# A change to a kernel

A Trainium2 kernel in raw Bass. Each change is traced through the code before it is run; then its result is given, and at the end why.

## The inputs

From the reference program:

~~~python
kernel_name = 'mk_gnn_preln_d2_gnn_r32_8db48f'
~~~

The reference program's inputs, by name, type and shape:

~~~text
x: float32 [625, 512]
src: int32 [10000]
dst: int32 [10000]
edge_type_3: int32 [10000]
node_type_3: int32 [625]
L0_gnn_W_rel: float32 [3, 512, 512]
L0_gnn_b_rel: float32 [3, 512]
L0_gnn_W_self: float32 [3, 512, 512]
L0_gnn_b_self: float32 [3, 512]
L1_gnn_W_qkv: float32 [1536, 512]
L1_gnn_b_qkv: float32 [1536]
L1_gnn_W_ff: float32 [512, 512]
L1_gnn_b_ff: float32 [512]
~~~

## The kernel

This version passes the check below. Parts that the changes do not touch are left out, as marked.

~~~python
from contextlib import ExitStack
import concourse.bass as bass
from concourse import mybir
F32 = mybir.dt.float32
F32R = mybir.dt.float32r
F16 = mybir.dt.float16
F8 = mybir.dt.float8e4
U32 = mybir.dt.uint32
I32 = mybir.dt.int32
ALU = mybir.AluOpType
ACT = mybir.ActivationFunctionType
AX = mybir.AxisListType
P = 128
BIG = 1.0e30
EPS = 1e-5
EXACT16 = 2048
def gnn_kernel(nc, x_d, src_d, dst_d, etype_d, ntype_d, wrel_d, brel_d, wself_d, bself_d,
               wqkv_d, bqkv_d, wff_d, bff_d, out_d):
    N, D = x_d.shape
    E = src_d.shape[0]
    R = wrel_d.shape[0]
    T = wself_d.shape[0]
    DK = 64
    H = D // DK
    KD = D // P
    NT = -(-N // P)
    NP = NT * P
    LAST = N - (NT - 1) * P
    EVEN = LAST // 16 * 16
    EL = 125
    EC = E // EL
    WIN = 32
    NW = NP // WIN
    G, F = 5, 3
    PIPE_AT, PIPE_STEP = 6, 1
    HALF = NP // 2
    SORTED = NT + T - 1
    SP = SORTED * P
    KEYS = NT * R * WIN
    SCALE = float(DK) ** -0.5
    BG = 32
    BROWS = 2 * BG + R + T
    NS, NPR = 3, 6
    assert (N, D, E, R, T) == (625, 512, 10000, 3, 3) and EC * EL == E
    with ExitStack() as ctx:
        def sb(name, shape, dt):
            return ctx.enter_context(nc.sbuf_tensor(name, shape, dt))
        def sem(name):
            return ctx.enter_context(nc.semaphore(name))
        xs = sb("xs", [P, NT, D], F32)
        ident = sb("ident", [P, P], F32)
        ident16 = sb("ident16", [P, P], F16)
        bhl = sb("bhl", [BROWS, D], F32R)
        bv_rows = sb("bv_rows", [P, D], F32)
        bff_rows = sb("bff_rows", [P, D], F32)
        ybuf = sb("ybuf", [P, 2, D], F32)
        edges_i = sb("edges_i", [EC, 3, EL], I32)
        edge_keys = sb("edge_keys", [P, 2, 96], F32)
        ntype_i = sb("ntype_i", [NT, P], I32)
        ntype_f = sb("ntype_f", [NT, P], F32)
        type_mask = sb("type_mask", [P, NT, T], F32)
        mask6 = sb("mask6", [P, NT, BROWS], F16)
        sel6 = sb("sel6", [P, R, BROWS], F16)
        cnt6 = sb("cnt6", [BROWS, NP], F32R)
        bqkv_r = sb("bqkv_r", [3 * KD, P], F32)
        bqk = sb("bqk", [P, 2 * KD], F32)
        chunk_mm = sb("chunk_mm", [EC, 2], F32)
        win_iota = sb("win_iota", [NW, 2], F32)
        c_iota = sb("c_iota", [NW, 2, EC], F32)
        cover = ybuf[0:NW, 1, 0:3 * EC].rearrange("w (k c) -> w k c", k=3)
        win_c = sb("win_c", [NW, 4], F32)
        type_base = sb("type_base", [P, T + 1], F32)
        tile_off = sb("tile_off", [1, 2, 8], F32)
        tile_off_i = sb("tile_off_i", [1, 8], I32)
        place_u = sb("place_u", [P, NT], U32)
        bounds = sb("bounds", [1, 3, 32], I32)
        bounds_f = sb("bounds_f", [1, 4, 32], F32)
        stats = sb("stats", [P, NT, 6], F32)
        mv = sb("mv", [P, 2, NT, 2], F32)
        rstd = sb("rstd", [P, 2, NT, 2], F32)
        warm = sb("warm", [P, 2], F32)
        shift = sb("shift", [P, 2, NT], F32)
        eps_c = sb("eps_c", [P, 1], F32)
        mask_add = sb("mask_add", [P, NT, NP], F32)
        neg_max = sb("neg_max", [P, NT, H], F32)
        denom = sb("denom", [P, NT, H], F32)
        recip = sb("recip", [P, 2, H], F32)
        norm = sb("norm", [P, 2, H], F32)
        Z_BYTES = 2 * KD * NP * 4
        W_BYTES = 2 * KD * D * 4
        RAW_BYTES = KD * D * 4
        ctx.enter_context(nc.sbuf_tensor("arena", [P, 167936 // 4], F32))
        arena0 = nc.sbuf_base - 167936
        def place(name, offset, shape, dt):
            return nc.alloc_sbuf_tensor_at(name, shape, dt, offset=arena0 + offset)
        o_z1, o_z0 = 0, Z_BYTES
        o_w = 2 * Z_BYTES
        o_raw = o_w + 2 * W_BYTES
        o_r4 = o_raw + 2 * RAW_BYTES + 2048
        o_ss = o_r4 + 4 * 4 * D * 2 * 4
        hs = place("hs", o_z1, [P, SORTED, D], F32)
        w_self = place("w_self", o_w, [P, T * KD * D], F32)
        hsT = place("hsT", o_w + T * KD * D * 4, [P, 4, KD, P], F32)
        zT = [place("zT_even", o_z0, [P, 2, KD, NP], F32R), place("zT_odd", o_z1, [P, 2, KD, NP], F32R)]
        h2T = place("h2T", o_z1, [P, 2, KD, NP], F32R)
        w_hl = [place(f"w_hl{i}", o_w + i * W_BYTES, [P, 2, KD, D], F32R) for i in range(2)]
        raw = [place(f"raw{i}", o_raw + i * RAW_BYTES, [P, KD, D], F32) for i in range(2)]
        h16 = place("h16", o_r4, [P, 2, NT, D], F16)
        adjT = place("adjT", o_r4 + 10240, [P, NT, R, NP], F16)
        adjT_res = place("adjT_res", o_r4 + 29440, [P, NT, R, NP], F8)
        key_hot = place("key_hot", o_r4 + 39040, [P, 2, G, KEYS], F16)
        row_hot = place("row_hot", o_r4 + 48640, [P, 2, G, P], F16)
        further_key = place("further_key", o_r4 + 51200, [P, F, KEYS], F16)
        further_row = place("further_row", o_r4 + 54080, [P, F, P], F16)
        iota = place("iota", o_r4 + 54848, [P, KEYS], F16)
        picked = place("picked", o_r4 + 55808, [P, 2, NW * G], F32)
        pick = place("pick", o_r4 + 56640, [EC, NW, G], F32)
        pick_iota = place("pick_iota", o_r4 + 57088, [EC, NW, G], F32)
        tiles_i = place("tiles_i", o_r4 + 57536, [EC, 2, EL], I32)
        mcount = place("mcount", o_r4 + 39040, [P, 2, 512], F32)
        edges_f = place("edges_f", o_r4 + 58624, [EC, 3, EL], F32)
        below = place("below", o_r4 + 60160, [P, P], F32)
        ones = place("ones", o_r4 + 60672, [P, P], F32)
        tile_iota = place("tile_iota", o_r4 + 61184, [P, 8], F32)
        full = place("full", o_r4 + 61216, [P, NT], F32)
        above = place("above", o_r4 + 61248, [P, T, NT], F32)
        place_f = place("place_f", o_r4 + 61312, [P, NT, T], F32)
        place_n = place("place_n", o_r4 + 61376, [P, NT], F32)
        zero_rows = place("zero_rows", o_ss, [P, D], F32)
        mlog = place("mlog", o_r4 + 43136, [P, 2, 512], F32)
        self_sum = place("self_sum", o_ss, [P, NT, D], F32)
        in0 = place("in0", o_z0, [P, NT, D], F32)
        wqkvT = place("wqkvT", o_r4, [P, 2, KD, 3 * D], F32R)
        wffT = place("wffT", o_r4 + 49152, [P, 2, KD, D], F32R)
        q_st = place("q_st", o_z0, [P, H, NP], F32R)
        k_hi = place("k_hi", o_z0 + 20480, [P, H, NP], F32R)
        k_lo = place("k_lo", o_z0 + 40960, [P, H, NP], F32R)
        v_sb = place("v_sb", o_z0 + 61440, [P, NT, D], F32)
        qk_f = place("qk_f", o_ss, [P, 2, NP], F32)
        s_sb = place("s_sb", o_r4, [P, NS, NP], F32)
        p_sb = place("p_sb", o_r4 + 7680, [P, NPR, NP], F32)
        pT = place("pT", o_z1, [P, NT * H, P], F32)
        msg_f = place("msg_f", o_r4 + 23040, [P, KD, P], F32)
        r_sb = place("r_sb", o_r4 + 25088, [P, KD, P], F32)
        msgT = place("msgT", o_r4 + 27136, [P, 2, 2, KD, P], F32R)
        sorted_d = nc.dram_tensor("sorted_rows", [SP, D], F32, kind="Internal").ap()
        self_d = nc.dram_tensor("self_rows", [SP, D], F32, kind="Internal").ap()
        banks = ctx.enter_context(nc.psum_tensor("banks", [P, 8, 512], F32))
        s_fill = sem("s_fill")
        s_edges = sem("s_edges")
        s_nodes = sem("s_nodes")
        s_x = sem("s_x")
        s_bias = sem("s_bias")
        s_b0 = sem("s_b0")
        s_bhi = sem("s_bhi")
        s_blo = sem("s_blo")
        s_raw = [sem("s_raw0"), sem("s_raw1")]
        s_keys = sem("s_keys")
        s_prep = sem("s_prep")
        s_chain = sem("s_chain")
        s_dst = sem("s_dst")
        s_hot = sem("s_hot")
        s_slot = sem("s_slot")
        s_further = sem("s_further")
        s_taken = sem("s_taken")
        s_again = sem("s_again")
        s_stored = sem("s_stored")
        s_half = sem("s_half")
        s_adj = sem("s_adj")
        s_type = sem("s_type")
        s_place = sem("s_place")
        s_wself = [sem(f"s_wself{t}") for t in range(T)]
        s_zero = sem("s_zero")
        s_scat = sem("s_scat")
        s_hs = [sem("s_hs0"), sem("s_hs1")]
        s_pipe = sem("s_pipe")
        s_pcopy = sem("s_pcopy")
        s_kept = sem("s_kept")
        s_self = sem("s_self")
        s_var = sem("s_var")
        s_factor = sem("s_factor")
        s_std = sem("s_std")
        s_y0 = sem("s_y0")
        s_y = sem("s_y")
        s_h16hi = sem("s_h16hi")
        s_whi = sem("s_whi")
        s_wlo = sem("s_wlo")
        s_unit = sem("s_unit")
        s_uhi = sem("s_uhi")
        s_ufree = sem("s_ufree")
        s_gemm = sem("s_gemm")
        s_acc = sem("s_acc")
        s_mc = sem("s_mc")
        s_ln = sem("s_ln")
        s_h16lo = sem("s_h16lo")
        s_mask = sem("s_mask")
        s_qk = sem("s_qk")
        s_qhi = sem("s_qhi")
        s_kcp = sem("s_kcp")
        s_kcl = sem("s_kcl")
        s_kcd = sem("s_kcd")
        s_sc = sem("s_sc")
        s_smax = sem("s_smax")
        s_exp = sem("s_exp")
        s_tr = sem("s_tr")
        s_pta = sem("s_pta")
        s_ptd = sem("s_ptd")
        s_pv = sem("s_pv")
        s_norm = sem("s_norm")
        s_rb = sem("s_rb")
        s_rsb = sem("s_rsb")
        s_msg = sem("s_msg")
        s_mhi = sem("s_mhi")
        s_mlo = sem("s_mlo")
        s_ff = sem("s_ff")
        s_xb = sem("s_xb")
        s_fin = sem("s_fin")
        s_out = [sem("s_out0"), sem("s_out1")]
        side = {w: [] for w in range(NW)}
        first_half = [("cnt", 0, 0)] + [("z", 0, dt, 0) for dt in range(KD)]
        for n, u in enumerate(first_half):
            side[NW - len(first_half) + n].append(u)
        def z_units(r):
            return [("z", r, dt, half) for dt in range(KD) for half in range(2)]
        schedule = [u for u in [("cnt", 1, 0)] + z_units(0) + z_units(1) if u not in first_half]
        for it in range(NT):
            schedule += [("gemm", 0, it), ("m", it, 0), ("m", it, 1)]
        schedule += z_units(2)
        wt_units = [("wt", g, kt) for g in range(3) for kt in range(KD)]
        for it in range(NT):
            schedule += [("gemm", 1, it)] + wt_units[3 * it:3 * it + 3]
        schedule += [("wt", 3, 0), ("wt", 3, 1)]
        for it in range(NT):
            schedule += [("gemm", 2, it), ("sum", it)]
            if it >= 2:
                schedule.append(("h2T", it - 2, 0))
            schedule.append(("ln", it))
            if it == 0:
                schedule += [("wt", 3, 2), ("wt", 3, 3)]
        schedule += [("v", 0, 0), ("v", 1, 0), ("h2T", 3, 0), ("v", 2, 0), ("h2T", 4, 0), ("v", 3, 0), ("v", 4, 0)]
        schedule += [("k", a, half) for a in range(KD) for half in range(2)]
        schedule += [("q", a, half) for a in range(KD) for half in range(2)]
        ring = [u for w in range(NW) for u in side[w]] + [u for u in schedule if u[0] not in ("gemm", "sum", "ln")]
        number = {u: n for n, u in enumerate(ring)}
        def bank(u):
            return banks[:, 5 + number[u] % 3, :]
# ... lines 247 to 253 left out
        def pipe_bank(u):
            return banks[:, 2 + pipe_no[u] % 3, :]
# ... lines 256 to 258 left out
        def m_cols(part):
            return (0, 4 * P) if part == 0 else (4 * P, P)
        TURN, PV, RB, FF, FF_STEP = 3.2, 2.8, 10.8, 2.2, 0.3
# ... lines 262 to 276 left out
        KCOPY = [(a, hh) for a in range(KD) for hh in range(2)]
        KCOPY_DVE = [(a, 1) for a in range(KD - 2, KD)]
        KCOPY_POOL = [c for c in KCOPY if c not in KCOPY_DVE]
        def split_count(n):
            return 4 * min(n, KD) + 2 * max(n - KD, 0)
        WINDOW_CHUNKS, PICK, PICKED, BOUNDS, EDGE_KEYS, MASKS, BIASES = 3, 6, 7, 10, 11, 14, 16
        BIASES_IN = 9 * 16
        FILLS = 25
# ... lines 285 to 288 left out
        def _(sp):
            sp.dma_start(edges_i[:, 1, :], dst_d.rearrange("(c p) -> c p", p=EL)).then_inc(s_dst, 16)
            sp.dma_start(edges_i[:, 0, :], src_d.rearrange("(c p) -> c p", p=EL)).then_inc(s_edges, 16)
            sp.wait_ge(s_fill, 2)
            sp.dma_start(xs[:, 0:NT - 1, :], x_d[0:(NT - 1) * P, :].rearrange("(t p) d -> p t d", p=P)
# ... lines 294 to 297 left out
            def self_weights(t):
                sp.dma_start(w_self[:, t * KD * D:(t + 1) * KD * D].rearrange("p (k n) -> p k n", k=KD),
                             wself_d[t].rearrange("(k p) n -> p k n", p=P)).then_inc(s_wself[t], 16)
# ... lines 301 to 332 left out
        def _(pool):
# ... lines 334 to 337 left out
            nc.gpsimd.affine_select(out=ident[:], in_=ident[:], compare_op=ALU.not_equal, fill=1.0, base=0,
                                    pattern=[[-1, P]], channel_multiplier=1).then_inc(s_fill, 1)
            nc.gpsimd.iota(win_iota[:], [[WIN, 2]], base=0, channel_multiplier=WIN,
                           allow_small_or_imprecise_dtypes=True).then_inc(s_fill, 1)
            nc.gpsimd.iota(c_iota[:, 0, :], [[1, EC]], base=1, channel_multiplier=0,
                           allow_small_or_imprecise_dtypes=True).then_inc(s_fill, 1)
            nc.gpsimd.iota(c_iota[:, 1, :], [[-1, EC]], base=EC, channel_multiplier=0,
                           allow_small_or_imprecise_dtypes=True).then_inc(s_fill, 1)
            nc.gpsimd.iota(pick_iota[:], [[0, NW], [-1, G]], base=0, channel_multiplier=1,
                           allow_small_or_imprecise_dtypes=True).then_inc(s_fill, 1)
            nc.gpsimd.memset(picked[:], 0.0).then_inc(s_fill, 1)
            nc.gpsimd.iota(iota[:], [[1, KEYS]], base=1, channel_multiplier=0,
                           allow_small_or_imprecise_dtypes=True).then_inc(s_fill, 1)
            nc.gpsimd.memset(edge_keys[:], 0.0).then_inc(s_fill, 1)
            pool.wait_ge(s_fill, 4)
            nc.gpsimd.tensor_copy(ident16[:], ident[:]).then_inc(s_fill, 1)
            nc.gpsimd.memset(zero_rows[:], 0.0).then_inc(s_fill, 1)
            nc.gpsimd.memset(ones[:], 1.0).then_inc(s_fill, 1)
            nc.gpsimd.memset(type_base[:], 0.0).then_inc(s_fill, 1)
            nc.gpsimd.iota(tile_iota[:], [[1, 8]], base=0, channel_multiplier=0,
                           allow_small_or_imprecise_dtypes=True).then_inc(s_fill, 1)
            nc.gpsimd.iota(full[:], [[P, NT]], base=0, channel_multiplier=0,
                           allow_small_or_imprecise_dtypes=True).then_inc(s_fill, 1)
            pool.wait_ge(s_fill, 17)
            nc.gpsimd.memset(full[:, 0:1], -1.0).then_inc(s_fill, 1)
            nc.gpsimd.affine_select(out=below[:], in_=ones[:], compare_op=ALU.is_gt, fill=0.0, base=0,
                                    pattern=[[1, P]], channel_multiplier=-1).then_inc(s_fill, 1)
            nc.gpsimd.memset(sel6[:], 0.0).then_inc(s_fill, 1)
# ... lines 366 to 370 left out
            def weights_lo(q, kt):
                pool.wait_ge(s_whi, q + 1)
                nc.gpsimd.tensor_tensor(w_hl[q % 2][:, 1, kt], raw[q % 2][:, kt],
                                        w_hl[q % 2][:, 0, kt].bitcast(F32), ALU.subtract).then_inc(s_wlo, 1)
# ... lines 375 to 421 left out
        def _(act):
            act.dma_start(edges_i[:, 2, :], etype_d.rearrange("(c p) -> c p", p=EL)).then_inc(s_edges, 16)
            act.wait_ge(s_fill, 1)
            act.dma_start(ntype_i[0:NT - 1, :], ntype_d[0:(NT - 1) * P].rearrange("(t p) -> t p", p=P)
# ... lines 426 to 433 left out
            def weights_hi(q):
                act.wait_ge(s_raw[q % 2], 16 * (q // 2 + 1))
                if q < 2:
                    act.wait_ge(s_pipe, len(pipe))
                else:
                    act.wait_ge(s_gemm, q - 1)
                nc.scalar.activation(w_hl[q % 2][:, 0], raw[q % 2][:], ACT.Copy).then_inc(s_whi, 1)
            def standard_deviation(layer, t0, t1, count):
                act.wait_ge(s_var, count)
                nc.scalar.activation(rstd[:, layer, t0:t1, 0], mv[:, layer, t0:t1, 1], ACT.Sqrt,
                                     bias=eps_c[:]).then_inc(s_std, 1)
            def store_window(w):
                act.wait_ge(s_slot, G * (w + 1))
                nc.scalar.activation(adjT[:, :, :, w * WIN:(w + 1) * WIN],
                                     banks[:, w % 2, 0:NT * R * WIN].rearrange("p (t r i) -> p t r i", t=NT, r=R),
                                     ACT.Copy).then_inc(s_adj, 1)
            act.wait_ge(s_fill, FILLS)
# ... lines 451 to 457 left out
            def rows0(it):
                nc.scalar.activation(in0[:, it, :], xs[:, it, :], ACT.Relu, bias=shift[:, 0, it:it + 1],
                                     scale=rstd[:, 0, it, 1:2]).then_inc(s_y0, 1)
            def h16_hi(it):
                act.wait_ge(s_y0, it + 1)
                nc.scalar.activation(h16[:, 0, it, :], in0[:, it, :], ACT.Copy).then_inc(s_h16hi, 1)
# ... lines 464 to 501 left out
            def pipe_copy(u):
                kind, t = u
                act.wait_ge(s_pipe, pipe_no[u] + 1)
                if kind == "turn":
                    to = hsT[:, t % 4]
                    if t >= 4:
                        act.wait_ge(s_pipe, pipe_no[("self", t - 4)] + 1)
                    ins = nc.scalar.activation(to, pipe_bank(u).rearrange("p (k i) -> p k i", k=KD), ACT.Copy)
                else:
                    ins = nc.scalar.activation(hs[:, t, :], pipe_bank(u), ACT.Copy)
                ins.then_inc(s_pcopy, 1)
# ... lines 513 to 601 left out
        def _(dve):
            links = [0]
            def chain(ins):
                links[0] += 1
                ins.then_inc(s_chain, 1)
                dve.wait_ge(s_chain, links[0])
# ... lines 608 to 610 left out
            nc.vector.tensor_reduce(chunk_mm[:, 1:2], edges_i[:, 1, :], AX.X, ALU.max).then_inc(s_keys, 1)
            nc.vector.tensor_scalar(tiles_i[:, 1, :], edges_i[:, 1, :], 5, None, ALU.arith_shift_right)
            dve.wait_ge(s_edges, 32)
            chain(nc.vector.tensor_scalar(tiles_i[:, 0, :], edges_i[:, 0, :], 7, None, ALU.arith_shift_right))
            nc.vector.scalar_tensor_tensor(out=edges_f[:, 1, :], in0=tiles_i[:, 1, :], scalar=float(KEYS - WIN),
                                           in1=edges_i[:, 1, :], op0=ALU.mult, op1=ALU.add)
            chain(nc.vector.scalar_tensor_tensor(out=edges_f[:, 2, :], in0=tiles_i[:, 0, :], scalar=float(R),
                                                 in1=edges_i[:, 2, :], op0=ALU.mult, op1=ALU.add))
            def statistics(layer, it):
                chain(nc.vector.bn_stats(stats[:, it, :], xs[:, it, :]))
                return nc.vector.bn_aggr(mv[:, layer, it, :], stats[:, it, :])
            dve.wait_ge(s_fill, 9)
            dve.wait_ge(s_prep, 1)
            low = banks[0:NW, 2, 0:EC]
            high = banks[0:NW, 2, EC:2 * EC]
            chain(nc.vector.tensor_scalar(cover[:, 0, :], low, win_iota[:, 1:2], None, ALU.is_lt))
            chain(nc.vector.scalar_tensor_tensor(out=cover[:, 1, :], in0=high, scalar=win_iota[:, 0:1],
                                                 in1=cover[:, 0, :], op0=ALU.is_ge, op1=ALU.mult))
            chain(nc.vector.tensor_tensor_reduce(cover[:, 2, :], cover[:, 1, :], c_iota[:, 0, :], 1.0, 0.0,
                                                 ALU.mult, ALU.max, win_c[:, 1:2]))
            chain(nc.vector.tensor_tensor_reduce(cover[:, 2, :], cover[:, 1, :], c_iota[:, 1, :], 1.0, 0.0,
                                                 ALU.mult, ALU.max, win_c[:, 0:1]))
            chain(nc.vector.tensor_scalar(win_c[:, 0:1], win_c[:, 0:1], -1.0, float(EC), ALU.mult, ALU.add))
            nc.vector.tensor_scalar(win_c[:, 2:3], win_c[:, 0:1], float(EC - 1), None, ALU.min
                                    ).then_inc(s_keys, 1)
            chain(nc.vector.scalar_tensor_tensor(out=edges_f[:, 1, :], in0=edges_f[:, 2, :], scalar=float(WIN),
                                                 in1=edges_f[:, 1, :], op0=ALU.mult, op1=ALU.add))
            nc.vector.scalar_tensor_tensor(out=edges_f[:, 0, :], in0=tiles_i[:, 0, :], scalar=-float(P),
                                           in1=edges_i[:, 0, :], op0=ALU.mult, op1=ALU.add).then_inc(s_keys, 1)
            nc.vector.tensor_scalar(edges_f[:, 1, :], edges_f[:, 1, :], 1.0, None, ALU.add).then_inc(s_keys, 1)
            dve.wait_ge(s_prep, 2)
            nc.vector.tensor_tensor(pick[:], pick_iota[:],
                                    banks[0:EC, 3, 64:64 + NW].unsqueeze(2).broadcast_to([EC, NW, G]),
                                    ALU.is_equal).then_inc(s_keys, 1)
            dve.wait_ge(s_prep, 3)
            nc.vector.tensor_copy(picked[0:EL], banks[0:EL, 4, 0:2 * NW * G].rearrange("p (k c) -> p k c", k=2)
                                  ).then_inc(s_keys, 1)
            def window_bounds():
                dve.wait_ge(s_prep, 4)
                brow = banks[0:1, 3, 0:2 * NW]
                chain(nc.vector.tensor_copy(bounds_f[:, 0:2, 0:NW], brow.rearrange("p (b w) -> p b w", b=2)))
                chain(nc.vector.scalar_tensor_tensor(out=bounds_f[:, 2, 0:NW], in0=bounds_f[:, 0, 0:NW], scalar=1.0,
                                                     in1=bounds_f[:, 1, 0:NW], op0=ALU.add, op1=ALU.max))
                chain(nc.vector.tensor_tensor(bounds_f[:, 3, 0:NW], bounds_f[:, 2, 0:NW], bounds_f[:, 0, 0:NW],
                                              ALU.subtract))
                chain(nc.vector.tensor_reduce(bounds_f[:, 3, NW:NW + 1], bounds_f[:, 3, 0:NW], AX.X, ALU.max))
                nc.vector.tensor_copy(bounds[:, 2, 0:NW + 1], bounds_f[:, 3, 0:NW + 1]).then_inc(s_keys, 1)
                nc.vector.tensor_copy(bounds[:, 0, 0:NW], bounds_f[:, 0, 0:NW]).then_inc(s_keys, 1)
                nc.vector.tensor_copy(bounds[:, 1, 0:NW], bounds_f[:, 2, 0:NW]).then_inc(s_keys, 1)
            def chunk_keys():
                nc.vector.tensor_copy(edge_keys[0:EL, :, 0:EC], banks[0:EL, 2, 192:192 + 2 * EC]
                                      .rearrange("p (k c) -> p k c", k=2)).then_inc(s_keys, 1)
            def node_types():
                dve.wait_ge(s_nodes, 32)
                nc.vector.tensor_copy(ntype_f[:], ntype_i[:]).then_inc(s_type, 1)
            def type_masks():
                dve.wait_ge(s_prep, 5)
                for t in range(T):
                    nc.vector.tensor_scalar(type_mask[:, :, t], banks[:, 4, 400:400 + NT], float(t), None,
                                            ALU.is_equal).then_inc(s_type, 1)
            def sorted_places():
                dve.wait_ge(s_prep, 6)
                ranks = banks[:, 4, 420:420 + (NT + 1) * T].rearrange("p (n t) -> p n t", t=T)
                chain(nc.vector.tensor_tensor(above[:], ranks[:, NT, :].unsqueeze(2).broadcast_to([P, T, NT]),
                                              full[:].unsqueeze(1).broadcast_to([P, T, NT]), ALU.is_gt))
                chain(nc.vector.tensor_reduce(type_base[:, 1:T + 1], above[:], AX.X, ALU.add))
                chain(nc.vector.tensor_tensor(type_base[:, 2:3], type_base[:, 1:2], type_base[:, 2:3], ALU.add))
                chain(nc.vector.scalar_tensor_tensor(
                    out=place_f[:], in0=type_base[:, 0:T].unsqueeze(1).broadcast_to([P, NT, T]), scalar=float(P),
                    in1=ranks[:, 0:NT, :], op0=ALU.mult, op1=ALU.add))
                chain(nc.vector.tensor_tensor(place_f[:], place_f[:], type_mask[:], ALU.mult))
                chain(nc.vector.tensor_reduce(place_n[:], place_f[:], AX.X, ALU.add))
                nc.vector.tensor_copy(place_u[:], place_n[:]).then_inc(s_place, 1)
            def tile_types():
                chain(nc.vector.tensor_scalar(tile_off[:, 0, :], tile_iota[0:1, :], type_base[0:1, 1:2], None,
                                              ALU.is_ge))
                chain(nc.vector.scalar_tensor_tensor(out=tile_off[:, 1, :], in0=tile_iota[0:1, :],
                                                     scalar=type_base[0:1, 2:3], in1=tile_off[:, 0, :],
                                                     op0=ALU.is_ge, op1=ALU.add))
                nc.vector.tensor_scalar(tile_off_i[:], tile_off[:, 1, :], float(KD * D), None, ALU.mult
                                        ).then_inc(s_place, 1)
            def masks():
                dve.wait_ge(s_fill, FILLS)
                dve.wait_ge(s_type, 1 + T)
                for g in range(3):
                    nc.vector.tensor_copy(mask6[:, :, g * BG + R:g * BG + R + T], type_mask[:]
                                          ).then_inc(s_keys, 1)
            def biases():
                dve.wait_ge(s_prep, 7)
                nc.vector.tensor_copy(bqk[:, 0:KD], banks[:, 5, KD:2 * KD]).then_inc(s_keys, 1)
                nc.vector.tensor_scalar(bqk[:, KD:2 * KD], banks[:, 5, 0:KD], -SCALE, None, ALU.mult
                                        ).then_inc(s_keys, 1)
            def factors(layer, t0, t1):
                chain(nc.vector.reciprocal(rstd[:, layer, t0:t1, 1], rstd[:, layer, t0:t1, 0]))
                nc.vector.scalar_tensor_tensor(out=shift[:, layer, t0:t1], in0=mv[:, layer, t0:t1, 0], scalar=-1.0,
                                               in1=rstd[:, layer, t0:t1, 1], op0=ALU.mult, op1=ALU.mult
                                               ).then_inc(s_factor, 1)
            def one_hots(to_row, to_key, row, key, w):
                nc.vector.tensor_scalar(to_row, iota[:, 0:P], -1.0, row, ALU.add, ALU.is_equal)
                return nc.vector.tensor_scalar(to_key, iota[:], float(KEYS * w), key, ALU.add, ALU.is_equal)
            def hot_group(w):
                par = w % 2
                if w >= 2:
                    dve.wait_ge(s_slot, G * (w - 1))
                for k in range(G):
                    n = w * G + k
                    one_hots(row_hot[:, par, k, :], key_hot[:, par, k, :], picked[:, 0, n:n + 1],
                             picked[:, 1, n:n + 1], w).then_inc(s_hot, 1)
            def all_groups(half):
                with dve.If(widest > G):
                    dve.wait_ge(s_adj, stored[half])
                    for w in range(half * NW // 2, (half + 1) * NW // 2):
                        lo = dve.value_load(bounds[0:1, 0, w:w + 1], min_val=0, max_val=EC)
                        hi = dve.value_load(bounds[0:1, 1, w:w + 1], min_val=1, max_val=EC)
                        with dve.Fori(lo, hi, F) as c:
                            dve.wait_ge(s_taken, dve.snap(asked, min_val=1, max_val=1 << 20))
                            dve.reg_add(asked, asked, F)
                            for k in range(F):
                                one_hots(further_row[:, k, :], further_key[:, k, :],
                                         edge_keys[:, 0, bass.ds(c + k, 1)], edge_keys[:, 1, bass.ds(c + k, 1)], w
                                         ).then_inc(s_further, 1)
                        dve.wait_ge(s_again, w + 1)
                        counts = banks[:, w % 2, 0:KEYS].rearrange("p (t r i) -> p t r i", t=NT, r=R)
                        chain(nc.vector.tensor_copy(adjT[:, :, :, w * WIN:(w + 1) * WIN], counts))
                        nc.vector.tensor_tensor(
                            adjT_res[:, :, :, w * WIN:(w + 1) * WIN], counts, adjT[:, :, :, w * WIN:(w + 1) * WIN],
                            ALU.subtract, saturate=False).then_inc(s_stored, 1)
                nc.vector.engine_nop().then_inc(s_half, 1)
            def unit_part(u):
                kind = u[0]
                b = bank(u)
                dve.wait_ge(s_unit, number[u] + 1)
                if u in act_done:
                    dve.wait_ge(s_uhi, act_done[u])
                if kind == "h2T":
                    it = u[1]
                    nc.vector.scalar_tensor_tensor(
                        out=h2T[:, 1, :, it * P:(it + 1) * P], in0=b.rearrange("p (k i) -> p k i", k=KD), scalar=0.0,
                        in1=h2T[:, 0, :, it * P:(it + 1) * P].bitcast(F32), op0=ALU.max, op1=ALU.subtract
                    ).then_inc(s_ufree, 1)
                elif kind == "cnt":
                    half = u[1]
                    cols = slice(half * HALF, (half + 1) * HALF)
                    lo_rows = slice(2 * BG, BROWS)
                    chain(nc.vector.tensor_copy(cnt6[:, cols], b[0:BROWS, 0:HALF]))
                    nc.vector.tensor_tensor(cnt6[lo_rows, cols], b[lo_rows, 0:HALF],
                                            cnt6[lo_rows, cols].bitcast(F32), ALU.subtract).then_inc(s_ufree, 1)
                elif kind == "z":
                    _, r, dt, half = u
                    cols = slice(half * HALF, (half + 1) * HALF)
                    nc.vector.tensor_tensor(zT[r % 2][:, 1, dt, cols], b[:, 0:HALF],
                                            zT[r % 2][:, 0, dt, cols].bitcast(F32), ALU.subtract
                                            ).then_inc(s_ufree, 1)
                elif kind == "wt":
                    _, g, kt = u
                    to = (lambda part: wqkvT[:, part, kt, g * D:(g + 1) * D]) if g < 3 else \
                         (lambda part: wffT[:, part, kt, :])
                    nc.vector.tensor_tensor(to(1), b, to(0).bitcast(F32), ALU.subtract).then_inc(s_ufree, 1)
                elif kind == "m":
                    _, it, part = u
                    n = m_units.index(u)
                    c0, cn = m_cols(part)
                    if n >= 2:
                        dve.wait_ge(s_ln, n - 1)
                    nc.vector.tensor_scalar(mcount[:, n % 2, 0:cn], b[:, 0:cn], 1.0, None, ALU.max
                                            ).then_inc(s_mc, 1)
                    nc.vector.tensor_scalar(mask_add[:, it, c0:c0 + cn], b[:, 0:cn], 0.0, BIG,
                                            ALU.is_equal, ALU.mult).then_inc(s_ufree, 1)
                elif kind == "v":
                    jt = u[1]
                    dve.wait_ge(s_bias, BIASES_IN)
                    nc.vector.tensor_tensor(v_sb[:, jt, :], b, bv_rows[:], ALU.add).then_inc(s_ufree, 1)
                elif kind == "q":
                    nc.vector.engine_nop().then_inc(s_ufree, 1)
                    if u[2] == 1 and u[1] < KD - 1:
                        split_q(u[1])
                else:
                    nc.vector.engine_nop().then_inc(s_ufree, 1)
                    if u[2] == 1:
                        split_k(u[1])
            def split_q(a):
                f = qk_f[:, (KD + a) % 2, :]
                for hh in range(2):
                    me, other = 64 * hh, 64 - 64 * hh
                    dve.wait_ge(s_qhi, 2 * a + hh + 1)
                    nc.vector.tensor_tensor(q_st[other:other + 64, 2 * a + hh, :], f[me:me + 64],
                                            q_st[me:me + 64, 2 * a + hh, :].bitcast(F32), ALU.subtract
                                            ).then_inc(s_qk, 1)
            def split_k(a):
                f = qk_f[:, a % 2, :]
                for hh in range(2):
                    me = 64 * hh
                    nc.vector.tensor_copy(k_hi[me:me + 64, 2 * a + hh, :], f[me:me + 64]).then_inc(s_qk, 1)
                for hh in range(2):
                    me = 64 * hh
                    dve.wait_ge(s_qk, 4 * a + hh + 1)
                    nc.vector.tensor_tensor(k_lo[me:me + 64, 2 * a + hh, :], f[me:me + 64],
                                            k_hi[me:me + 64, 2 * a + hh, :].bitcast(F32), ALU.subtract
                                            ).then_inc(s_qk, 1)
# ... lines 810 to 820 left out
            for it in range(NT):
                ins = nc.vector.bn_stats(stats[:, it, :], xs[:, it, :])
            chain(ins)
            for it in range(NT):
                ins = nc.vector.bn_aggr(mv[:, 0, it, :], stats[:, it, :])
# ... lines 826 to 836 left out
            for w in range(NW):
                if w == 3:
                    dve.wait_ge(s_keys, EDGE_KEYS)
                    widest = dve.value_load(bounds[0:1, 2, NW:NW + 1], min_val=1, max_val=EC)
                if w + 1 in stored:
                    all_groups(stored.index(w + 1))
# ... lines 843 to 854 left out
            for u in schedule:
                if u[0] == "sum":
                    it = u[1]
                    dve.wait_ge(s_self, 16 * NT)
                    dve.wait_ge(s_acc, it + 1)
                    chain(nc.vector.tensor_tensor(self_sum[:, it, :], banks[:, it, :], self_sum[:, it, :],
                                                  ALU.add))
                    chain(nc.vector.scalar_tensor_tensor(out=xs[:, it, :], in0=self_sum[:, it, :], scalar=0.0,
                                                         in1=xs[:, it, :], op0=ALU.max, op1=ALU.add))
                    statistics(1, it).then_inc(s_var, 1)
# ... lines 865 to 870 left out
            for step in attention:
# ... lines 872 to 892 left out
                elif kind == "norm":
                    dve.wait_ge(s_exp, H * (n + 1))
                    if n >= 2:
                        dve.wait_ge(s_rb, n - 1)
                    chain(nc.vector.reciprocal(recip[:, n % 2, :], denom[:, n, :]))
                    nc.vector.scalar_tensor_tensor(out=norm[:, n % 2, :], in0=neg_max[:, n, :], scalar=BIG / 2,
                                                   in1=recip[:, n % 2, :], op0=ALU.is_lt, op1=ALU.mult
# ... lines 900 to 917 left out
        def _(pe):
            mm = nc.tensor.matmul
            PASSES = ((0, 0), (0, 1), (1, 0))
            pe.wait_ge(s_fill, 4)
            pe.wait_ge(s_keys, 2)
            for k in range(2):
                ins = mm(banks[0:NW, 2, k * EC:(k + 1) * EC], chunk_mm[:, k:k + 1].broadcast_to([EC, NW]),
                         ident[0:EC, 0:EC], start=(k == 0), stop=True, skip_group_check=True)
            ins.then_inc(s_prep, 1)
            pe.wait_ge(s_keys, WINDOW_CHUNKS)
            mm(banks[0:EC, 3, 64:64 + NW], win_c[:, 2:3].broadcast_to([NW, EC]), ident[0:NW, 0:NW], start=True,
               stop=True, skip_group_check=True).then_inc(s_prep, 1)
            pe.wait_ge(s_keys, PICK)
            for k in range(2):
                ins = mm(banks[0:EL, 4, k * NW * G:(k + 1) * NW * G], edges_f[:, k, :],
                         pick[:].rearrange("c w k -> c (w k)"), start=(k == 0), stop=True, skip_group_check=True)
            ins.then_inc(s_prep, 1)
            for k, col in enumerate((2, 1)):
                mm(banks[0:1, 3, k * NW:(k + 1) * NW], win_c[:, col:col + 1], ident[0:NW, 0:NW],
                   start=(k == 0), stop=True, skip_group_check=True)
            for k in range(2):
                ins = nc.tensor.transpose(banks[0:EL, 2, 192 + k * EC:192 + (k + 1) * EC], edges_f[:, k, :],
                                          ident[0:EC, 0:EC])
            ins.then_inc(s_prep, 1)
            pe.wait_ge(s_type, 1)
# ... lines 943 to 947 left out
            def first_chunks(w):
                if w >= 2:
                    pe.wait_ge(s_adj, w - 1)
                for k in range(G):
                    pe.wait_ge(s_hot, w * G + k + 1)
                    mm(banks[:, w % 2, 0:KEYS], row_hot[:, w % 2, k, :], key_hot[:, w % 2, k, :],
                       start=(k == 0), stop=True, skip_group_check=True).then_inc(s_slot, 1)
            first_chunks(0)
            pe.wait_ge(s_type, 1 + T)
            pe.wait_ge(s_fill, FILLS)
            mm(banks[:, 4, 420:420 + NT * T], below[:], type_mask[:].rearrange("p n t -> p (n t)"), start=True,
               stop=True, skip_group_check=True)
            for it in range(NT):
                ins = mm(banks[:, 4, 420 + (it + 1) * T:420 + (NT + 1) * T].rearrange("p (n t) -> p n t", t=T), ones[:],
                         type_mask[:, it:it + 1, :].broadcast_to([P, NT - it, T]),
                         start=False, stop=True, skip_group_check=True)
            ins.then_inc(s_prep, 1)
            def all_chunks(half):
                with pe.If(widest > G):
                    pe.wait_ge(s_adj, stored[half])
                    for w in range(half * NW // 2, (half + 1) * NW // 2):
                        count = pe.value_load(bounds[0:1, 2, w:w + 1], min_val=1, max_val=EC)
                        if w >= 2:
                            pe.wait_ge(s_stored, w - 1)
                        mm(banks[:, w % 2, 500:501], ident16[:], ident16[:, 0:1], start=True, stop=True,
                           skip_group_check=True)
                        with pe.Fori(0, count, F):
                            pe.wait_ge(s_further, pe.snap(filled, min_val=1, max_val=1 << 20))
                            pe.reg_add(filled, filled, F)
                            for k in range(F):
                                mm(banks[:, w % 2, 0:KEYS], further_row[:, k, :], further_key[:, k, :],
                                   start=False, stop=True, skip_group_check=True).then_inc(s_taken, 1)
                        mm(banks[:, w % 2, 500:501], ident16[:], ident16[:, 0:1], start=False, stop=True,
                           skip_group_check=True).then_inc(s_again, 1)
            def adjacency_of(half):
                pe.wait_ge(s_adj, NW // 2 * (half + 1))
                pe.wait_ge(s_half, half + 1)
# ... lines 985 to 1001 left out
            def take_bank(u):
                if number[u] == 0:
                    pe.wait_ge(s_keys, BIASES)
                if number[u] >= 3:
                    pe.wait_ge(s_ufree, number[u] - 2)
            def unit(u):
# ... lines 1008 to 1016 left out
                elif kind == "cnt":
# ... lines 1018 to 1023 left out
                    for it in range(NT):
                        a, z = max(it * P, half * HALF), min((it + 1) * P, (half + 1) * HALF)
                        if a < z:
                            mm(b[0:BROWS, a - half * HALF:z - half * HALF], mask6[:, it, :],
                               ident16[:, a - it * P:z - it * P], start=(a == half * HALF), stop=False,
                               skip_group_check=True)
                    with pe.If(widest > EXACT16 // EL):
                        for r in range(R):
                            for jt in range(NT):
                                mm(b[0:BROWS, 0:HALF], sel6[:, r, :], adjT_res[:, jt, r, cols], start=False,
                                   stop=False, skip_group_check=True)
                    for r in range(R):
                        for jt in range(NT):
                            ins = mm(b[0:BROWS, 0:HALF], sel6[:, r, :], adjT[:, jt, r, cols], start=False,
                                     stop=(r == R - 1 and jt == NT - 1), skip_group_check=True)
                elif kind == "z":
# ... lines 1040 to 1045 left out
                    pairs = [(p, jt) for jt in range(NT) for p in range(2)]
                    def add(adj, pick, start, stop):
                        for n, (p, jt) in enumerate(pick):
                            ins = mm(b[:, 0:HALF], h16[:, p, jt, feats], adj[:, jt, r, cols],
                                     start=(start and n == 0), stop=(stop and n == len(pick) - 1),
                                     skip_group_check=True)
                        return ins
                    add(adjT, pairs[:-1], True, False)
                    with pe.If(widest > EXACT16 // EL):
                        add(adjT_res, pairs, False, False)
                    ins = add(adjT, pairs[-1:], False, True)
                elif kind == "m":
                    _, it, part = u
                    tiles = range(4) if part == 0 else range(4, NT)
                    items = [(r, jt) for jt in tiles for r in range(R)]
                    def add(adj, pick, start, stop):
                        for n, (r, jt) in enumerate(pick):
                            rows = (jt - tiles[0]) * P
                            ins = mm(b[:, rows:rows + P], adj[:, jt, r, it * P:(it + 1) * P], ident16[:],
                                     start=(start and n == 0), stop=(stop and n == len(pick) - 1),
                                     skip_group_check=True)
                        return ins
                    add(adjT, items[:-1], True, False)
                    with pe.If(widest > EXACT16 // EL):
                        add(adjT_res, items, False, False)
                    ins = add(adjT, items[-1:], False, True)
                elif kind == "wt":
                    _, g, kt = u
# ... lines 1074 to 1094 left out
            def gemm(to, lhs, it, weights, c0, cn, start=True):
                n = 0
                for kt in range(KD):
                    for pl, pw in PASSES:
                        ins = mm(to, lhs[:, pl, kt, it * P:(it + 1) * P], weights[:, pw, kt, c0:c0 + cn],
                                 start=(start and n == 0), stop=(n == 3 * KD - 1), skip_group_check=True)
                        n += 1
                return ins
            for w in range(NW):
                if w:
                    first_chunks(w)
                if w == 2:
                    pe.wait_ge(s_keys, EDGE_KEYS)
                    pe.wait_ge(s_place, 2)
                    widest = pe.value_load(bounds[0:1, 2, NW:NW + 1], min_val=1, max_val=EC)
                    _, offsets = nc.values_load_multi_w_load_instructions(
                        tile_off_i[0:1, 0:SORTED], engines=(pe.engine,), min_val=0, max_val=(T - 1) * KD * D,
# ... lines 1112 to 1208 left out
def load_bounds(eng, nc, bounds, row, nw, last):
    _, values = nc.values_load_multi_w_load_instructions(
        bounds[0:1, row, 0:nw], engines=(eng.engine,), min_val=0, max_val=last,
        skip_runtime_bounds_check_because="the vector engine clamped them")
    return values
INPUTS = ["x", "src", "dst", "edge_type_3", "node_type_3", "L0_gnn_W_rel", "L0_gnn_b_rel", "L0_gnn_W_self",
          "L0_gnn_b_self", "L1_gnn_W_qkv", "L1_gnn_b_qkv", "L1_gnn_W_ff", "L1_gnn_b_ff"]
def kernel(**inputs):
# ... lines 1217 to 1221 left out
    for name in INPUTS:
        a = np.ascontiguousarray(inputs[name])
        arrays[f"in_{name}_dram"] = a
        args.append(nc.dram_tensor(f"in_{name}_dram", a.shape, mybir.dt.from_np(a.dtype), kind="ExternalInput").ap())
    shape = inputs["x"].shape
    args.append(nc.dram_tensor("out_0_dram", shape, F32, kind="ExternalOutput").ap())
# ... lines 1228 to 1231 left out
~~~

## The check

Each version is built for the chip and then run in the instruction-level simulator with its race detector on. The run must end, and the outputs must be finite and agree with the reference within bounds. A version can fail by a data race, a semaphore race, a deadlock, NaN or inf, wrong values, a read of memory that it has not written, or a refusal by the build. The simulator fills memory that was never written with NaN and refuses most reads of bytes that still belong to an earlier tile.

## Change 1, to the kernel above

~~~diff
--- before.py
+++ after.py
@@ -31,7 +31,7 @@
     EC = E // EL
     WIN = 32
     NW = NP // WIN
-    G, F = 5, 3
+    G, F = 6, 1
     PIPE_AT, PIPE_STEP = 6, 1
     HALF = NP // 2
     SORTED = NT + T - 1
@@ -109,23 +109,23 @@
         adjT = place("adjT", o_r4 + 10240, [P, NT, R, NP], F16)
         adjT_res = place("adjT_res", o_r4 + 29440, [P, NT, R, NP], F8)
         key_hot = place("key_hot", o_r4 + 39040, [P, 2, G, KEYS], F16)
-        row_hot = place("row_hot", o_r4 + 48640, [P, 2, G, P], F16)
-        further_key = place("further_key", o_r4 + 51200, [P, F, KEYS], F16)
-        further_row = place("further_row", o_r4 + 54080, [P, F, P], F16)
+        row_hot = place("row_hot", o_r4 + 50560, [P, 2, G, P], F16)
+        further_key = place("further_key", o_r4 + 53632, [P, F, KEYS], F16)
+        further_row = place("further_row", o_r4 + 54592, [P, F, P], F16)
         iota = place("iota", o_r4 + 54848, [P, KEYS], F16)
         picked = place("picked", o_r4 + 55808, [P, 2, NW * G], F32)
-        pick = place("pick", o_r4 + 56640, [EC, NW, G], F32)
-        pick_iota = place("pick_iota", o_r4 + 57088, [EC, NW, G], F32)
-        tiles_i = place("tiles_i", o_r4 + 57536, [EC, 2, EL], I32)
+        pick = place("pick", o_r4 + 56768, [EC, NW, G], F32)
+        pick_iota = place("pick_iota", o_r4 + 57248, [EC, NW, G], F32)
+        tiles_i = place("tiles_i", o_r4 + 57728, [EC, 2, EL], I32)
         mcount = place("mcount", o_r4 + 39040, [P, 2, 512], F32)
-        edges_f = place("edges_f", o_r4 + 58624, [EC, 3, EL], F32)
-        below = place("below", o_r4 + 60160, [P, P], F32)
-        ones = place("ones", o_r4 + 60672, [P, P], F32)
-        tile_iota = place("tile_iota", o_r4 + 61184, [P, 8], F32)
-        full = place("full", o_r4 + 61216, [P, NT], F32)
-        above = place("above", o_r4 + 61248, [P, T, NT], F32)
-        place_f = place("place_f", o_r4 + 61312, [P, NT, T], F32)
-        place_n = place("place_n", o_r4 + 61376, [P, NT], F32)
+        edges_f = place("edges_f", o_r4 + 58752, [EC, 3, EL], F32)
+        below = place("below", o_r4 + 60256, [P, P], F32)
+        ones = place("ones", o_r4 + 60768, [P, P], F32)
+        tile_iota = place("tile_iota", o_r4 + 61280, [P, 8], F32)
+        full = place("full", o_r4 + 61312, [P, NT], F32)
+        above = place("above", o_r4 + 61344, [P, T, NT], F32)
+        place_f = place("place_f", o_r4 + 61408, [P, NT, T], F32)
+        place_n = place("place_n", o_r4 + 61472, [P, NT], F32)
         zero_rows = place("zero_rows", o_ss, [P, D], F32)
         mlog = place("mlog", o_r4 + 43136, [P, 2, 512], F32)
         self_sum = place("self_sum", o_ss, [P, NT, D], F32)
~~~

### Trace

1. The diff, in order.
   - `G, F = 5, 3` becomes `6, 1`. This alters the shapes of `key_hot`, `row_hot`, `further_key`, `further_row`, `picked`, `pick` and `pick_iota`, the columns used in bank 4, the counts on `s_hot`, `s_slot`, `s_further` and `s_taken`, and the test `widest > G`.
   - The second hunk moves `row_hot`, `further_key`, `further_row`, `pick`, `pick_iota`, `tiles_i`, `edges_f`, `below`, `ones`, `tile_iota`, `full`, `above`, `place_f` and `place_n` inside the region at `o_r4`. `key_hot`, `iota`, `picked`, `mcount` and `mlog` keep their starts.

2. Does any new buffer run into the next one? The shape constants are NT=5, NP=640, NW=20, KEYS=480, EC=80, EL=125. Bytes per partition, relative to `o_r4`:
   - `key_hot` 39040 + 2·6·480·2 = 50560, the start of `row_hot`.
   - `row_hot` + 2·6·128·2 = 53632, the start of `further_key`.
   - `further_key` + 960 = 54592, the start of `further_row`; + 256 = 54848, the start of `iota`.
   - `iota` + 960 = 55808; `picked` + 2·120·4 = 56768; `pick` + 480 = 57248; `pick_iota` + 480 = 57728.
   - `tiles_i` + 1000 = 58728, next start 58752. `edges_f` + 1500 = 60252, next 60256.
   - `below` 60768, `ones` 61280, `tile_iota` 61312, `full` 61332 (next 61344), `above` 61404 (next 61408), `place_f` 61468 (next 61472), `place_n` 61492.
   
   The region is 4·4·512·2·4 = 65536 bytes, so `zero_rows` at `o_ss` is not reached. All starts are multiples of 4. No two live neighbours overlap.

3. Do the late tenants of the same bytes now meet an earlier reader? `mcount` (39040 to 43136) and `mlog` (43136 to 47232) lie inside `key_hot`, and lay there under the old size too. `mcount` is written in `unit_part` after `dve.wait_ge(s_unit, number[u] + 1)`. The PE reaches an "m" unit after the window matmuls, whose reads of `key_hot` come earlier in its in-order stream.
   `wqkvT` ends at 49152 and `wffT` covers 49152 to 65536. The tail of `key_hot`, 48640 to 50560, was formerly `row_hot`; both are written by DVE and read by the same PE matmuls, so the ordering chain is the same set of instructions. `picked` feeds DVE one-hots that precede the last `s_hot`, which the PE waits on before any weight transpose; `iota` feeds these and the one-hots in `all_groups`, which precede the `s_half` that the PE waits on in `adjacency_of`. The moved `below`, `ones`, `edges_f` and `pick` are PE operands from before the windows' end. The places chain reads `place_n` before `s_place` is raised, and the PE waits `s_place` 2 at w == 2. That closes the aliasing.

4. PSUM. The picked keys take `banks[0:EL, 4, 0:2 * NW * G]`, columns 0 to 240 instead of 0 to 200. The type row sits at 400 to 405 and ranks at 420 to 438, so there is no meeting. Each matmul has 120 output columns, well below 512. The k=0 matmul has start=True and k=1 start=False on columns 120 to 240: the first clears the bits of the whole bank, so the second overwrites, as the Trainium skill's page on PSUM states. Bank 3 uses columns 0 to 40 and 64 to 84, independent of G. The window bank keeps 480 columns plus column 500.

5. Are the values right with a sixth chunk? `pick_iota[c,w,k]` is c − k and is compared with the first chunk of the window, so slot k selects chunk first + k. For first = 79, k = 1..5 select nothing and the matmul gives key 0. `one_hots` compares `iota + KEYS*w`, which is at least 1, so key 0 matches nothing. A sixth chunk outside the window carries only keys of other windows; for w = 0 the matched values are 1 to 480, for w = 19 they are 9121 to 9600, disjoint and exact in fp32. When chunk 6 does belong to the window it is now counted once, as needed.
   `picked[0:EL]` has the view [125, 2, 120], matching the rearranged bank; partitions 125 to 127 stay zero from the memset.

6. The fast-path semaphores.
   - w=0: DVE raises `s_hot` to 6; the PE waits 1..6 and raises `s_slot` to 6; ACT waits `G * 1` = 6.
   - w=2: DVE waits `s_slot` ≥ 6·1, so window 0's six slots of parity 0 have been read; the PE waits `s_adj` ≥ 1 before overwriting bank 0.
   - w=19: DVE waits 108, `s_hot` ends at 120, ACT waits 120.
   
   Every constant is written with G. `s_keys` increments in `masks`, `biases`, `window_bounds` do not depend on G, so PICKED = 7 and the rest stand. Nothing disagrees here.

7. The slow path with F = 1. DVE runs `dve.Fori(lo, hi, F)` and the PE `pe.Fori(0, count, F)` with count = hi − lo, so both make hi − lo trips. Each trip raises `s_further` by 1 and `s_taken` by 1, and `asked` and `filled` advance by F = 1. One slot is refilled only after a wait on `s_taken`. The starting values of `asked` and `filled` are in lines left out; the printed steps are consistent with a base that does not depend on F, or on F itself, and no claim is made beyond that. Does `c + k` stay in bounds? With k = 0 the last c is at most 79, below the 96 columns of `edge_keys`; the old overrun past hi disappears.

8. Could the changed threshold expose unwritten bytes? `widest > G` guards both `all_groups` and `all_chunks` with the same G. `adjT_res` is read only under `widest > EXACT16 // EL`, which is widest > 16, and 16 exceeds 6, so it is always written by the slow path before it is read. With widest = 6 both engines now skip: DVE still raises `s_half` by `engine_nop`, and `adjacency_of` gets its `s_half` and its `s_adj` of 10 and 20 from ACT. `s_again`, `s_taken` and `s_stored` are waited on only inside the branch in the printed lines. A cycle is therefore not formed.

9. Are the new operands legal? The one-hots remain fp16 SBUF writes with fp32 [P,1] scalars at partition 0, and the matmul operands remain fp16 [128, 128] and [128, 480]. Slices `row_hot[:, par, k, :]` for k = 5, par = 1 end exactly at the buffer's end, 53632.

10. Weighing. The riskiest new access is the enlarged `key_hot` reaching 50560 over the old `row_hot` bytes and `wffT`; the moved offset `o_r4 + 50560` closes it in space, and `s_unit` after the PE's window reads closes it in time. The remaining doubt is the unseen start values of the slow-path registers. The forecast is that this version passes.

Verdict before the run: it passes the check (chance of passing: 90 in 100).

### Result

The version deadlocked.

~~~text
DeadlockException: Deadlock detected!
simulate(): machine quiescent with 37 timeline(s) still parked — deadlock:
  core 0 I-134: parked on SemWait { wait: SyncWait { sync_type: semaphore, id: 142, ant_name: Some("s_wlo"), wait_mode: sem_ge_imm, wait_value: Some(12), wait_reg: None }, receive_overhead_ns: 0 }
  core 0 I-1753: parked on SemWait { wait: SyncWait { sync_type: semaphore, id: 112, ant_name: Some("s_chain"), wait_mode: sem_ge_imm, wait_value: Some(33), wait_reg: None }, receive_overhead_ns: 7 }
  core 0 I-250: parked on SemWait { wait: SyncWait { sync_type: semaphore, id: 149, ant_name: Some("s_ln"), wait_mode: sem_ge_imm, wait_value: Some(1), wait_reg: None }, receive_overhead_ns: 8 }
[cut]
~~~

## Trying a fix

The message, cut after three entries, has I-1753 waiting for `s_chain` at 33; `s_wlo` 12 and `s_ln` 1 are likely downstream waits. `chain` adds to `links[0]` while the kernel is built, but in `all_groups` its instruction stands inside `dve.If(widest > G)`. Each half thus adds ten to the expected count even when the branch is skipped. About 22 printed links outside it, likely issued earlier, plus ten make 33 the first wait afterwards. `G, F = 6, 1` lets a likely `widest` of 6 skip the branch, so those ten increments never come. A repair can keep conditional links out of `links[0]` and still order `tensor_copy` before the subtraction. A semaphore used only there, waited at `w + 1`, does both; restoring G would only hide the fault. No other printed `chain` stands inside an If.

~~~diff
--- before.py
+++ after.py
@@ -166,4 +166,5 @@
         s_again = sem("s_again")
         s_stored = sem("s_stored")
+        s_recopied = sem("s_recopied")
         s_half = sem("s_half")
         s_adj = sem("s_adj")
@@ -732,5 +733,6 @@
                         dve.wait_ge(s_again, w + 1)
                         counts = banks[:, w % 2, 0:KEYS].rearrange("p (t r i) -> p t r i", t=NT, r=R)
-                        chain(nc.vector.tensor_copy(adjT[:, :, :, w * WIN:(w + 1) * WIN], counts))
+                        nc.vector.tensor_copy(adjT[:, :, :, w * WIN:(w + 1) * WIN], counts).then_inc(s_recopied, 1)
+                        dve.wait_ge(s_recopied, w + 1)
                         nc.vector.tensor_tensor(
                             adjT_res[:, :, :, w * WIN:(w + 1) * WIN], counts, adjT[:, :, :, w * WIN:(w + 1) * WIN],
~~~

With the branch skipped, neither `links[0]` nor `s_chain` moves, so the next link's wait matches. With it taken in both halves, windows 0 to 19 raise the new semaphore to 1 to 20, as `w + 1` asks. One more semaphore stays within the 256 on the core, of which some are reserved. The risks are left-out code that relies on the branch being taken, or a race along the newly skipped path that the deadlock hid; the printed `s_adj` and `s_half` waits cover the adjacency reads, so a pass is likely. Chance of passing: 88 in 100.

The patched version passed the check.

The pass confirms that the conditional links caused the deadlock. With the inferred `widest` of 6 the branch is skipped, so the run did not exercise the two changed lines inside it, and the patched version was not run on a chip. The patch cures the fault. It keeps the copy ordered before the subtraction and all of change 1, and gives up no overlap; its cost is one semaphore. The printed code shows no other place to mend.

## Why change 1 failed

The rule that decides the case comes from the code: a wait that is reached even when a runtime branch is skipped must not count, in a target fixed while the program is built, increments that run only inside that branch. Before the change the test was `widest > 5`, and the branch ran on the checked input, so the counted links and the executed ones agreed.

A chip would hang too: the Trainium skill's page on debugging hangs lists unsatisfiable semaphore waits as a cause.

The trace in hindsight. Step 8 went wrong. It saw that "With widest = 6 both engines now skip" and listed `s_again`, `s_taken` and `s_stored` as waited on only inside the branch, then concluded that no cycle is formed. It left out `s_chain`, which is raised inside that branch through `chain(...)` and waited on elsewhere in the DVE stream. No cycle is needed, since a missing increment is enough. Step 6's "Nothing disagrees here" was false for the same reason: it looked at the counts written with G and those on `s_adj` and `s_keys`, but not at `s_chain`, whose build-time targets exceed the increments issued once the branch is skipped.

The failure shows that `widest > 6` is false on the checked input, and the earlier pass that `widest > 5` is true, so widest is 6 by inference. Step 8 had picked that very value. An input with widest at most 5 would hang the original kernel too (not run).

The placement arithmetic in step 2 recounts correctly.

To carry over. When a change moves the threshold of a runtime branch, list every semaphore incremented inside it, helpers such as `chain` included. Check that each wait outside still holds when the branch is skipped, above all where the target is a Python counter advanced at build time.
